# A change to a kernel

A Trainium2 kernel in raw Bass. Each change is traced through the code before it is run; then its result is given, and at the end why.

## The inputs

The reference program's inputs, by name, type and shape:

~~~text
L0_attn_x: float32 [8, 512, 128]
L0_attn_Wq: float32 [128, 128]
L0_attn_bq: float32 [128]
L0_attn_Wk: float32 [128, 128]
L0_attn_bk: float32 [128]
L0_attn_Wv: float32 [128, 128]
L0_attn_bv: float32 [128]
L0_attn_Wo: float32 [128, 128]
L0_attn_bo: float32 [128]
L0_ffn_conv_w: float32 [128, 128, 3]
L0_ffn_conv_b: float32 [128]
L0_ffn_wqkv: float32 [384, 128]
L0_ffn_bqkv: float32 [384]
L0_ffn_wo: float32 [128, 128]
L0_ffn_bo: float32 [128]
L0_ffn_ln1_g: float32 [128]
L0_ffn_ln1_b: float32 [128]
L0_ffn_gate_w: float32 [128, 8]
L0_ffn_gate_b: float32 [8]
L0_ffn_w1: float32 [8, 128, 512]
L0_ffn_b1: float32 [8, 512]
L0_ffn_w2: float32 [8, 512, 128]
L0_ffn_b2: float32 [8, 128]
L0_ffn_ln2_g: float32 [128]
L0_ffn_ln2_b: float32 [128]
~~~

## The kernel

This version passes the check below. Parts that the changes do not touch are left out, as marked.

~~~python
from contextlib import ExitStack
import numpy as np
import concourse.bass as bass
from concourse import mybir
ALU = mybir.AluOpType
ACT = mybir.ActivationFunctionType
AX = mybir.AxisListType
F32 = mybir.dt.float32
F32R = mybir.dt.float32r
BF16 = mybir.dt.bfloat16
B, S, D = 8, 512, 128
H, DH = 16, 8
E, FF = 8, 512
TC = S // 128
FC = FF // 128
G, HG = 4, 4
# ... lines 17 to 25 left out
TICKS = 64
P2_AT = 24
PV_LAG = 5
EXPERTS_AT = 112
DOWN_LAG = 6
# ... lines 31 to 36 left out
    def count(self, per_unit, k):
        return per_unit * self.n + k
def wait(eng, sem, value):
    if isinstance(value, int) and value <= 0:
        return
    eng.wait_ge(sem, value)
def macaron(nc, x, Wq, bq, Wk, bk, Wv, bv, Wo, bo, conv_w, conv_b, wqkv, bqkv, wo, bo2, ln1_g, ln1_b,
            gate_w, gate_b, w1, b1, w2, b2, ln2_g, ln2_b, out):
    with ExitStack() as ctx:
# ... lines 46 to 54 left out
        hid_ps = psum("hid_ps")
        y_ps = psum("y_ps")
        misc = psum("misc")
        w1h, w1l = sb("w1h", [128, E * FF], F32R), sb("w1l", [128, E * FF], F32R)
# ... lines 59 to 91 left out
        x1h, x1l = sb("x1h", [128, S], F32R), sb("x1l", [128, S], F32R)
# ... lines 93 to 116 left out
        dram = [nc.dram_tensor(f"{n}_dram", [3, H, DH, S], BF16).ap() for n in ("q_parts", "k_parts")]
# ... lines 118 to 120 left out
        for n in """
# ... lines 122 to 128 left out
            c_cT c_cTs c_x1 c_x1p c_xn c_xnT c_x1h c_x1f c_x1l gate_out gate_in
            c_gate f_in e_in e_stored m_in m_in2 m_stored c_lg c_gmax c_lg2 c_eg c_gsum c_ginv c_pr c_prT c_prTs
            h_mm h_hi h_full h_lo h_lo_last y_mm y_gated y_acc
            e_T e_t e_zn e_zg e_zb e_x
            m_xn m_xT m_xh m_xl m_q m_mq m_k m_qk m_s m_max m_sc m_ex m_sum m_inv m_wt m_w m_v m_o m_out m_t
            m_x
        """.split():
            assert n not in s, n
            s[n] = sem(n)
        def col(k):
            return cols[:, k:k + 1]
        def chunk(ap, c):
            return ap[:, c * 128:(c + 1) * 128]
        def rows_of(dram, b):
            at = dram[b:b + 1] if isinstance(b, int) else dram[bass.ds(b, 1)]
            return at.rearrange("a (c p) d -> p (a c) d", p=128)
        def chunks(tile):
            return tile[:].rearrange("p (c d) -> p c d", c=TC)
        s["ld_w"] = [sem(f"ld_w{k}") for k in range(GATE_RING)]
        LAST_UNIT = UNITS - 1
# ... lines 149 to 160 stand in the diff
            if back == "mid":
                return MID_FIRST <= i0 < MID_FIRST + B
            return 0 <= i0 - back <= LAST_UNIT
        def wait_misc(pe, tick, i, i0):
            before = [(t, b, n, per, k, 0) for t, b, n, per, k in misc_uses if t < tick]
            earlier = [(t, b, n, per, k, 1) for t, b, n, per, k in misc_uses]
            for t, b, n, per, k, ago in reversed(earlier + before):
                if in_iteration(i0 - ago, b):
                    u = i - ago - (MID_FIRST if b == "mid" else b)
                    name = "a_r1" if n == "a_m3r" else n
                    wait(pe, s[name], per * u + k)
                    return
        def run(eng, iteration):
            for i in (-1, 0, 1):
                iteration(i, i % 2, i)
            for a, b in ((2, MID_FIRST), (MID_FIRST, MID_FIRST + B)):
                with eng.Fori(a, b, 2) as r:
# ... lines 178 to 181 left out
        def walk(i, parity, i0, unit_tick, mid_tick=None):
            for t in range(TICKS):
                if mid_tick and in_iteration(i0, "mid"):
                    mid_tick(t, Unit(i - MID_FIRST, parity), i, i0)
                for back in (2, 1, 0, -1):
                    if in_iteration(i0, back):
                        unit_tick(t + TICKS * back, Unit(i - back, (parity - back) % 2), t, i, i0)
        def staged(k):
            return gate_b128[:, k % GATE_RING, :], s["ld_w"][k % GATE_RING], 16 * (k // GATE_RING + 1)
        def split_of(k):
            if k < E:
                return [w[:, k * FF:(k + 1) * FF] for w in (w1h, w1l)]
            return [w[:, (k - E) * FC:(k - E + 1) * FC, :].rearrange("p f d -> p (f d)") for w in (w2h, w2l)]
        def is_last(T, t, i0):
            return i0 - (T - t) // TICKS == LAST_UNIT
# ... lines 197 to 201 left out
        SPLIT_EVERY = TICKS // (2 * E)
        NM_AT = {17 + 16 * g: g for g in range(G)}
# ... lines 204 to 207 left out
        def _(sp):
            def load(dst, src, name):
                sp.dma_start(dst, src).then_inc(s[name], 16)
# ... lines 211 to 216 left out
            load(vec_rows[V_CONV:V_CONV + 1, :], row(conv_b), "ld_vec")
            load(vec_rows[V_BQ:V_BQ + 2, :], bqkv[0:2 * D].rearrange("(a n) -> a n", a=2), "ld_vec")
            for k, v in ((V_G1, ln1_g), (V_B1, ln1_b), (V_MBQ, bq), (V_MBK, bk), (V_MBV, bv))[0:5]:
                load(vec_rows[k:k + 1, :], row(v), "ld_vec")
            load(vec_rows[V_B2:V_B2 + E, :], b2, "ld_vec")
            load(wqkv_raw, wqkv.rearrange("(j o) i -> o j i", j=3), "ld_qkv")
            load(wo_raw, wo, "ld_wo")
            for k, v in enumerate((Wq, Wk, Wv)):
                load(mws[:, k, :], v, "ld_mid")
            for dst, v in ((bv_b, bqkv[2 * D:3 * D]), (bo_b, bo2), (g2_b, ln2_g),
                           (b2_b, ln2_b), (mbo_b, bo)):
                load(dst[:], v.partition_broadcast(128), "ld_bc")
            load(gb_b[:], gate_b.partition_broadcast(128), "ld_bc")
            load(mwo[:], Wo, "ld_small")
            load(gws[:], gate_w, "ld_small")
            load(stream[B // 2:], x[B // 2:], "ld_x")
            def wait_sp(sem, value):
# ... lines 234 to 240 stand in the diff
                        sp.dma_start(dram[k].rearrange("a h d q -> (h d) a q"), parts[k][:]).then_inc(s["parts_out"], 16)
                if T in LOADS_AT:
                    g = LOADS_AT[T]
                    wait_sp(s["parts_out"], u.count(32, 32))
                    wait_sp(s["a_s2"], (u.n - 1) * 64 + 16 * g + 16)
                    wait_sp(s["pack_zero"], 2)
                    wait_sp(s["pack_in"], u.count(192 * G, 192 * g))
                    hs = slice(g * HG, (g + 1) * HG)
                    for k, packed in ((0, Qp), (1, Kp)):
                        for row, part in enumerate(PART_OF_ROW[k]):
# ... lines 251 to 258 stand in the diff
                        sp.dma_start(Qp[MAX_ROW + part:MAX_ROW + part + 1, g * HG:(g + 1) * HG, :],
                                     m_parts[:, part, :]).then_inc(s["a_m_in"], 16)
                if T == 119:
                    wait_sp(s["c_prTs"], u.count(1, 1))
                    wait_sp(s["gate_in"], u.count(32, 0))
                    sp.dma_start(gate_dram, gateT[:]).then_inc(s["gate_out"], 16)
                for half, at in ((0, 120), (1, 151)):
                    if T == at:
                        es = slice(half * GATE_RING, (half + 1) * GATE_RING)
                        wait_sp(s["gate_out"], u.count(16, 16))
                        wait_sp(s["y_gated"], u.count(8, half * GATE_RING))
                        if i0 < 2:
                            sp.wait_ge(s["set_wl"], 2 * E)
                        wait_sp(s["gate_in"], u.count(32, 16 * half))
                        sp.dma_start(gate_b128[:], gate_dram[es].partition_broadcast(128))\
                            .then_inc(s["gate_in"], 16)
                if T == 18 - TICKS and i0 >= 0:
# ... lines 276 to 281 left out
                        sp.dma_start(chunks(f_xn), rows_of(stream, u.n % B)).then_inc(s["f_in"], 16)
                if T == 180:
                    wait_sp(s["e_stored"], u.count(16, 0))
                    if i0 > MID_FIRST:
                        wait_sp(s["m_stored"], ended_mids(i, i0) * 16 + 16)
                    src = rows_of(x, u.n % B) if i0 < MID_FIRST else rows_of(stream, u.n % B)
                    sp.dma_start(chunks(resid), src).then_inc(s["e_in"], 16)
                if T == 191:
                    wait_sp(s["e_x"], u.count(1, 1))
                    sp.dma_start(rows_of(out, u.n % B), chunks(resid)).then_inc(s["e_stored"], 16)
            def ended_mids(i, i0):
                return i - MID_FIRST + 1 if i0 < MID_FIRST + B else B
            def mid(t, b, i, i0):
                if t == 0:
                    wait_sp(s["e_stored"], (b.n + 1) * 16)
                    wait_sp(s["m_out"], b.count(1, 0))
                    sp.dma_start(chunks(m_xn), rows_of(out, b.n % B)).then_inc(s["m_in"], 16)
# ... lines 299 to 305 stand in the diff
            run(sp, lambda i, p, i0: walk(i, p, i0, tick, mid))
            sp.wait_ge(s["e_stored"], 16 * UNITS)
        @block.gpsimd
        def _(pool):
            pool.memset(ident[:], 0.0).then_inc(s["ident0"], 1)
            pool.wait_ge(s["ident0"], 1)
            pool.affine_select(out=ident[:], in_=ident[:], compare_op=ALU.not_equal, fill=1.0, base=0,
                               pattern=[[-1, 128]], channel_multiplier=1).then_inc(s["ident_ready"], 1)
            pool.memset(Qp[:].bitcast(F32), 0.0).then_inc(s["pack_zero"], 1)
            pool.memset(minus_half[:], -0.5).then_inc(s["heads0"], 1)
            pool.memset(eps_t[:], EPS).then_inc(s["heads0"], 1)
            pool.memset(heads8[:], 1.0).then_inc(s["heads0"], 1)
            pool.wait_ge(s["heads0"], 3)
            blocks = heads8[:].rearrange("p (h d) -> p h d", d=DH)
            pool.affine_select(out=blocks, in_=blocks, compare_op=ALU.is_ge, fill=0.0, base=0,
                               pattern=[[-DH, H], [0, DH]], channel_multiplier=1).then_inc(s["heads1"], 1)
            pool.wait_ge(s["heads1"], 1)
            pool.affine_select(out=blocks, in_=blocks, compare_op=ALU.is_ge, fill=0.0, base=DH - 1,
                               pattern=[[DH, H], [0, DH]], channel_multiplier=-1).then_inc(s["heads_ready"], 1)
            def load_expert(k):
                src = w1[k] if k < E else w2[k - E].rearrange("(f p) d -> p f d", p=128)
                dst, loaded, _ = staged(k)
                if k >= E:
                    dst = dst.rearrange("p (f d) -> p f d", f=FC)
                if k >= GATE_RING:
                    pool.wait_ge(s["set_wl"], k + 1 - GATE_RING)
                pool.dma_start(dst, src).then_inc(loaded, 16)
# ... lines 333 to 336 left out
                wait(pool, s[f"{key}_mv"], n + 1)
                pool.tensor_tensor(ve[:], mv[:, :, 1], eps_t[:], ALU.add).then_inc(s[f"{key}_ve"], 1)
                wait(pool, s[f"{key}_ve"], n + 1)
                pool.tensor_tensor(ve[:], ve[:], minus_half[:], ALU.pow).then_inc(s[f"{key}_rs"], 1)
            def per_chunk(v):
                return v[:].unsqueeze(1).to_broadcast([128, TC, D])
            def tick(T, u, t, i, i0):
                if i0 == 0 and T == t and t % SPLIT_EVERY == 0:
                    k = t // SPLIT_EVERY
                    high, low = split_of(k)
                    pool.wait_ge(s["set_wh"], k + 1)
                    pool.tensor_tensor(low, staged(k)[0], high.bitcast(F32), ALU.subtract).then_inc(s["set_wl"], 1)
                if i0 == 0 and T == t and t % SPLIT_EVERY == 1 and t // SPLIT_EVERY + GATE_RING < 2 * E:
                    load_expert(t // SPLIT_EVERY + GATE_RING)
                if T == 22 - TICKS:
                    inv_std("f", u.n)
                    if i0 < 0:
# ... lines 354 to 360 stand in the diff
                    n = m // 2
                    wait(pool, s["h_hi"], u.count(32, n + 1))
# ... lines 363 to 369 stand in the diff
                    wait(pool, s["y_acc"], u.count(8, e))
                    ya = yacc[u.parity]
                    pool.tensor_tensor(ya[:], ya[:], gated[:], ALU.add).then_inc(s["y_acc"], 1)
                if T == 185:
                    inv_std("e", u.n)
                if T == 187:
                    wait(pool, s["e_zn"], u.count(1, 1))
                    wait(pool, s["g2_half"], 2)
                    pool.tensor_tensor(zn[:].rearrange("p (c d) -> p c d", c=TC),
                                       zn[:].rearrange("p (c d) -> p c d", c=TC), per_chunk(g2_b), ALU.mult)\
                        .then_inc(s["e_zg"], 1)
                    wait(pool, s["e_zg"], u.count(1, 1))
                    pool.tensor_tensor(zn[:].rearrange("p (c d) -> p c d", c=TC),
                                       zn[:].rearrange("p (c d) -> p c d", c=TC), per_chunk(b2_b), ALU.add)\
                        .then_inc(s["e_zb"], 1)
            def mid(t, b, i, i0):
                if t == 4:
                    inv_std("m", b.n)
            run(pool, lambda i, p, i0: walk(i, p, i0, tick, mid))
        @block.scalar
        def _(act):
# ... lines 391 to 398 left out
            def tick(T, u, t, i, i0):
# ... lines 400 to 404 left out
                if T == 26 - TICKS:
                    wait(act, s["f_xT"], u.count(1, 1))
                    wait(act, s["f_conv"], u.count(1, 0))
                    if in_iteration(i0, "mid"):
                        wait(act, s["m_v"], i - MID_FIRST + 1)
                    wait(act, s["zero_v"], 1)
                    act.activation(xh[:, 1:S + 1], misc[:], ACT.Copy).then_inc(s["f_xh"], 1)
                    if i0 < 0:
                        set_up()
                if T == 36 - TICKS:
                    wait(act, s["f_conv"], u.count(1, 1))
                    wait(act, s["f_qk"], u.count(2, 0))
                    act.activation(ch[:], misc[:], ACT.Identity, bias=col(V_CONV)).then_inc(s["f_ch"], 1)
                    wait(act, s["c_x1"], u.n - 1)
                    act.activation(conv[u.parity][:], misc[:], ACT.Identity, bias=col(V_CONV))\
                        .then_inc(s["f_c"], 1)
                for k, at, bias in ((0, 38 - TICKS, V_BQ), (1, 41 - TICKS, V_BK)):
                    if T == at:
                        wait(act, s["f_qk"], u.count(2, k + 1))
# ... lines 424 to 430 stand in the diff
                            act.wait_ge(s["ld_mid"], 48)
                            act.activation(mwh[:], mws, ACT.Copy).then_inc(s["set_mh"], 1)
                if T in NM_AT:
                    g = NM_AT[T]
# ... lines 435 to 442 stand in the diff
                    n, j = divmod(T - P2_AT, HG)
                    wait(act, s["a_s2"], u.count(64, T - P2_AT + 1))
                    wait(act, s["a_pv"], u.count(16, n - 1))
                    act.activation(probs[:, n % 2, j, :], score2[(T - P2_AT) % 2][:], ACT.Exp, scale=SCALE)\
                        .then_inc(s["a_exp"], 1)
                if T - 42 in (0, 16, 32, 48):
                    g = (T - 42) // 16
                    wait(act, s["a_pv"], u.count(16, 4 * g + 4))
                    wait(act, s["a_ctxT"], u.count(4, g))
                    wait(act, s["c_x1"], u.n)
                    act.activation(ctxT[:], ctx_ps[:], ACT.Copy).then_inc(s["a_ctx"], 1)
                if T == 95:
# ... lines 455 to 465 stand in the diff
                    wait(act, s["c_prT"], u.count(1, 1))
                    wait(act, s["gate_out"], u.count(16, 0))
                    act.activation(gateT[:], misc[0:E, :], ACT.Copy).then_inc(s["c_prTs"], 1)
                m = T - EXPERTS_AT
                if 0 <= m < 64 and m % 2 == 0:
                    n = m // 2
                    wait(act, s["h_mm"], u.count(32, n + 1))
                    wait_lo(act, u, n - 1, is_last(T, t, i0))
                    act.activation(hid[:, n % 2, :], hid_ps[:], ACT.Relu, bias=col(n)).then_inc(s["h_full"], 1)
                if T == 183:
                    wait(act, s["e_T"], u.count(1, 1))
                    if i0 < UNITS + 1:
                        wait(act, s["c_xnT"], u.n + 2)
                    act.activation(zn[:], misc[:], ACT.Copy).then_inc(s["e_t"], 1)
            def mid(t, b, i, i0):
                if t == 8:
# ... lines 482 to 484 left out
                if t == 10:
                    wait(act, s["m_q"], b.count(1, 1))
                    act.activation(mq[:], misc[:], ACT.Identity, bias=col(V_MBQ)).then_inc(s["m_mq"], 1)
                if t == 21:
                    wait(act, s["m_sc"], b.count(1, 1))
                    act.activation(m_xn[:], m_xn[:], ACT.Exp, scale=SCALE).then_inc(s["m_ex"], 1)
            def iteration(i, p, i0):
# ... lines 492 to 494 left out
                walk(i, p, i0, tick, mid)
            run(act, iteration)
        @block.vector
        def _(dve):
# ... lines 499 to 534 left out
                    last = dve.bn_aggr(mv[:, c, :], st[:, c, :])
                last.then_inc(s[f"{key}_mv"], 1)
            def normalise(key, n, dst, src, done):
                _, mv, rs, _ = ln[key]
                wait(dve, s[f"{key}_rs"], n + 1)
                for c in range(TC):
                    last = dve.tensor_scalar(chunk(dst, c), src(c), mv[:, c, 0:1], rs[:, c:c + 1],
                                             ALU.subtract, ALU.mult)
                last.then_inc(s[done], 1)
            def tick(T, u, t, i, i0):
                m = T - EXPERTS_AT - 1
                if 0 <= m < 64 and m % 2 == 0:
                    n = m // 2
                    wait(dve, s["h_full"], u.count(32, n + 1))
                    wait(dve, s["y_mm"], u.count(32, n + 1 - RING))
                    dve.tensor_copy(hidh[:, n % RING, :], hid[:, n % 2, :]).then_inc(s["h_hi"], 1)
                    if is_last(T, t, i0):
# ... lines 552 to 558 stand in the diff
                    wait(dve, s["gate_in"], u.count(32, 16 * (e // GATE_RING + 1)))
                    wait(dve, s["y_acc"], u.count(8, e))
                    dve.scalar_tensor_tensor(out=gated[:], in0=y_ps[:], scalar=col(V_B2 + e),
                                             in1=gate_b128[:, e % GATE_RING, :], op0=ALU.add, op1=ALU.mult)\
                        .then_inc(s["y_gated"], 1)
                if T == 184:
                    wait(dve, s["e_t"], u.count(1, 1))
                    moments("e", u.n, lambda c: chunk(zn, c))
                if T == 186:
                    normalise("e", u.n, zn, lambda c: chunk(zn, c), "e_zn")
                if T == 190:
                    wait(dve, s["e_zb"], u.count(1, 1))
                    wait(dve, s["e_in"], u.count(16, 16))
                    dve.tensor_tensor(resid[:], resid[:], zn[:], ALU.add).then_inc(s["e_x"], 1)
                if 0 <= T < 64:
                    h, qc = divmod(T, TC)
                    g = h // HG
                    wait(dve, s["a_s1"], u.count(64, T + 1))
                    if T % 16 == 0:
# ... lines 578 to 590 stand in the diff
                if T in CTX_AT:
                    g = CTX_AT[T]
                    turned = misc[:].rearrange("p (c j r) -> p c j r", c=TC, j=HG)
                    wait(dve, s["a_ctxT"], u.count(4, g + 1))
                    wait(dve, s["c_cT"], u.count(1, 0))
                    dve.reciprocal(rden[:], turned[:, :, :, DH]).then_inc(s["a_rden"], 1)
                    wait(dve, s["a_rden"], u.count(4, g + 1))
# ... lines 598 to 625 stand in the diff
                        .then_inc(s["c_lg"], 1)
                    wait(dve, s["c_lg"], u.count(1, 1))
                    dve.tensor_reduce(gmax[:], lg[:], AX.X, ALU.max).then_inc(s["c_gmax"], 1)
# ... lines 629 to 635 stand in the diff
                    dve.reciprocal(ginv[:], gsum[:]).then_inc(s["c_ginv"], 1)
                    wait(dve, s["c_ginv"], u.count(1, 1))
                    dve.tensor_tensor(gate[u.parity][:], eg[:], ginv[:].unsqueeze(2).to_broadcast([128, TC, E]),
                                      ALU.mult).then_inc(s["c_pr"], 1)
                if T == 21 - TICKS:
                    wait(dve, s["f_in"], u.count(16, 16))
# ... lines 642 to 666 stand in the diff
                        if i0 < 0 and k == 1:
                            set_up_rest()
                if T == 58 - TICKS:
                    wait(dve, s["f_v"], u.count(1, 1))
                    wait(dve, s["a_pv"], (u.n - 1) * 16)
                    dve.tensor_tensor(V[u.parity][:, :, :, 0:DH],
                                      misc[:].rearrange("p (c h d) -> p c h d", c=TC, h=H),
                                      bv_b[:].rearrange("p (h d) -> p h d", h=H).unsqueeze(1)
                                      .to_broadcast([128, TC, H, DH]), ALU.add).then_inc(s["f_vs"], 1)
            def by_offset(ap):
                return ap.rearrange("p (n s r) -> p n r s", n=NSG, r=DIL)
            def over_steps(v):
                return v[:].unsqueeze(3).to_broadcast([128, NSG, DIL, SEG // DIL])
            def mid(t, b, i, i0):
                if t == 3:
                    wait(dve, s["m_in"], b.count(16, 16))
# ... lines 683 to 689 stand in the diff
                    wait(dve, s["m_k"], b.count(1, 1))
                    wait(dve, s["m_mq"], b.count(1, 1))
                    dve.scalar_tensor_tensor(out=mq[:], in0=misc[:], scalar=col(V_MBK), in1=mq[:],
                                             op0=ALU.add, op1=ALU.mult).then_inc(s["m_qk"], 1)
                if t == 20:
                    wait(dve, s["m_s"], b.count(1, 1))
                    dve.tensor_reduce(mmax[:], by_offset(misc[:]), AX.X, ALU.max).then_inc(s["m_max"], 1)
# ... lines 697 to 703 stand in the diff
                    dve.reciprocal(minv[:], msum[:]).then_inc(s["m_inv"], 1)
                    wait(dve, s["m_inv"], b.count(1, 1))
# ... lines 706 to 737 stand in the diff
                pe.wait_ge(s["ld_conv"], 16)
                for j in range(3):
                    last = pe.transpose(turned_conv[:, j * D:(j + 1) * D], conv_raw[:, :, j], ident[:])
                last.then_inc(s["set_cT"], 1)
                pe.wait_ge(s["ld_qkv"], 16)
                for j in range(3):
                    last = pe.transpose(turned_qkv[:, j * D:(j + 1) * D], wqkv_raw[:, j, :], ident[:])
                last.then_inc(s["set_qT"], 1)
                pe.wait_ge(s["ld_wo"], 16)
                pe.transpose(turned_wo[:, 0:D], wo_raw, ident[:]).then_inc(s["set_oT"], 1)
                pe.wait_ge(s["ld_small"], 32)
                pe.wait_ge(s["set_ql"], 1)
            pe.wait_ge(s["ident_ready"], 1)
            def tick(T, u, t, i, i0):
                p = u.parity
                if T == 26 - TICKS:
                    wait_misc(pe, t, i, i0)
# ... lines 755 to 760 left out
                if T == 36 - TICKS:
                    wait_misc(pe, t, i, i0)
                    wait(pe, s["f_xl"], u.count(1, 1))
                    for j in range(3):
                        last = three(misc[:], cwh[:, j, :], cwl[:, j, :], xh[:, j:j + S], xl[:, j:j + S],
                                     start=(j == 0), stop=(j == 2))
                    last.then_inc(s["f_conv"], 1)
                for k, at in ((0, 38 - TICKS), (1, 41 - TICKS)):
                    if T == at:
                        wait_misc(pe, t, i, i0)
                        wait(pe, s["f_cl"], u.count(1, 1))
                        three(misc[:], qkh[:, k, :], qkl[:, k, :], ch[:], cl[:]).then_inc(s["f_qk"], 1)
                if T == 58 - TICKS:
# ... lines 774 to 776 left out
                        last = pe.matmul(chunk(misc, c), chunk(conv[p], c), wvT[:], start=True, stop=True)
                    last.then_inc(s["f_v"], 1)
                if T in NM_AT:
                    g = NM_AT[T]
                    wait_misc(pe, t, i, i0)
                    wait(pe, s["a_max"], u.count(64, 16 * g + 16))
                    pe.transpose(misc[0:HG * TC, 0:128], negmax[:, g % 2, :], ident[:]).then_inc(s["a_nmT"], 1)
                if T in CTX_AT:
                    g = CTX_AT[T]
                    wait_misc(pe, t, i, i0)
                    wait(pe, s["a_ctx"], u.count(4, g + 1))
                    for c in range(TC):
                        last = pe.transpose(chunk(misc, c), chunk(ctxT, c), ident[:])
                    last.then_inc(s["a_ctxT"], 1)
                if T == 95:
                    wait_misc(pe, t, i, i0)
                    wait(pe, s["a_norm"], u.count(4, 4))
# ... lines 794 to 813 stand in the diff
                    last.then_inc(s["c_gate"], 1)
                if T == 118:
                    wait_misc(pe, t, i, i0)
                    wait(pe, s["c_pr"], u.count(1, 1))
                    for c in range(TC):
                        last = pe.transpose(misc[0:E, c * 128:(c + 1) * 128], gate[p][:, c, :], ident[:])
                    last.then_inc(s["c_prT"], 1)
                if T == 183:
                    wait_misc(pe, t, i, i0)
                    wait(pe, s["y_acc"], u.count(8, 8))
                    for c in range(TC):
                        last = pe.transpose(chunk(misc, c), chunk(yacc[p], c), ident[:])
                    last.then_inc(s["e_T"], 1)
                if P2_AT <= T < P2_AT + 64:
                    k = T - P2_AT
                    n, j = divmod(k, HG)
                    g, kc = divmod(n, TC)
# ... lines 831 to 840 left out
                    pe.matmul(score1[T % 2][:], Qp[0:SCORE_ROWS, h, qc * 128:(qc + 1) * 128],
                              Kp[0:SCORE_ROWS, h, :], start=True, stop=True).then_inc(s["a_s1"], 1)
                k = T - P2_AT - PV_LAG
                if 0 <= k < 64 and k % HG == 0:
                    n = k // HG
                    g, kc = divmod(n, TC)
                    wait(pe, s["a_exp"], u.count(64, 4 * n + 4))
                    if n == 0:
                        wait(pe, s["f_vs"], u.count(1, 1))
                        wait(pe, s["zero_v"], 1)
                    if kc == 0:
                        wait(pe, s["a_ctx"], u.count(4, g))
                    for j in range(HG):
                        last = pe.matmul(ctx_ps[32 * j:32 * j + DH + 1, :], V[p][:, kc, g * HG + j, :],
                                         probs[:, n % 2, j, :], start=(kc == 0), stop=(kc == TC - 1))
                    last.then_inc(s["a_pv"], 1)
                m = T - EXPERTS_AT
# ... lines 858 to 869 stand in the diff
                    e, f = divmod(n, FC)
                    wait_lo(pe, u, n + 1, is_last(T, t, i0))
                    if f == 0:
                        wait(pe, s["y_gated"], u.count(8, e))
                        if i0 < 2:
                            wait(pe, s["set_wl"], 2 * E)
                    three(y_ps[:], w2h[:, n, :], w2l[:, n, :], hidh[:, n % RING, :], hidl[:, n % RING, :],
                          start=(f == 0), stop=(f == FC - 1)).then_inc(s["y_mm"], 1)
            def mid(t, b, i, i0):
                if t == 8:
                    wait_misc(pe, t, i, i0)
                    wait(pe, s["m_xn"], b.count(1, 1))
# ... lines 882 to 888 stand in the diff
                        three(misc[:], mwh[:, k, :], mwl[:, k, :], mxh, mxl).then_inc(s[done], 1)
                if t == 20:
# ... lines 891 to 897 stand in the diff
                        last = pe.matmul(chunk(misc, c), chunk(m_xn, c), mwo[:], start=True, stop=True)
                    last.then_inc(s["m_out"], 1)
            run(pe, lambda i, p, i0: walk(i, p, i0, tick, mid))
_INS = ["L0_attn_x", "L0_attn_Wq", "L0_attn_bq", "L0_attn_Wk", "L0_attn_bk", "L0_attn_Wv", "L0_attn_bv",
        "L0_attn_Wo", "L0_attn_bo", "L0_ffn_conv_w", "L0_ffn_conv_b", "L0_ffn_wqkv", "L0_ffn_bqkv", "L0_ffn_wo",
        "L0_ffn_bo", "L0_ffn_ln1_g", "L0_ffn_ln1_b", "L0_ffn_gate_w", "L0_ffn_gate_b", "L0_ffn_w1", "L0_ffn_b1",
        "L0_ffn_w2", "L0_ffn_b2", "L0_ffn_ln2_g", "L0_ffn_ln2_b"]
def kernel(**inputs):
    import concourse.bacc as bacc
    from concourse.bass_utils import run_bass_kernel_spmd
    nc = bacc.Bacc("TRN2", target_bir_lowering=False, num_devices=1)
    arrays, args = {}, []
    for name in _INS:
        a = np.ascontiguousarray(inputs[name])
        arrays[f"in_{name}"] = a
        args.append(nc.dram_tensor(f"in_{name}", a.shape, mybir.dt.from_np(a.dtype), kind="ExternalInput").ap())
    args.append(nc.dram_tensor("out", (B, S, D), F32, kind="ExternalOutput").ap())
    macaron(nc, *args)
    return run_bass_kernel_spmd(nc, [arrays], core_ids=[0]).results[0]["out"]
~~~

## The check

Each version is built for the chip and then run in the instruction-level simulator with its race detector on. The run must end, and the outputs must be finite and agree with the reference within bounds. A version can fail by a data race, a semaphore race, a deadlock, NaN or inf, wrong values, a read of memory that it has not written, or a refusal by the build. The simulator fills memory that was never written with NaN and refuses most reads of bytes that still belong to an earlier tile.

## Change 1, to the kernel above

~~~diff
--- before.py
+++ after.py
@@ -149,12 +149,12 @@
         misc_uses = sorted(
             [(17 + 16 * g - TICKS * b, b, "a_m3r", 4, g + 1) for g, b in ((0, 0), (1, 0), (2, 0), (3, 1))]
             + [(44 + 16 * g - TICKS * b, b, "a_norm", 4, g + 1) for g, b in ((0, 0), (1, 0), (2, 1), (3, 1))]
-            + [(31, 1, "c_cTs", 1, 1), (34, 1, "c_x1p", 1, 1), (46, 1, "c_x1f", 1, 1), (50, 1, "c_lg", 1, 1),
+            + [(31, 1, "c_cTs", 1, 1), (35, 1, "c_x1p", 1, 1), (45, 1, "c_x1h", 1, 1), (51, 1, "c_lg", 1, 1),
                (54, 1, "c_prTs", 1, 1), (55, 2, "e_t", 1, 1)]
             + [(26, -1, "f_xl", 1, 1), (36, -1, "f_cl", 1, 1), (38, -1, "f_r1", 2, 1), (41, -1, "f_r1", 2, 2),
                (58, -1, "f_vs", 1, 1)]
             + [(8, "mid", "m_xl", 1, 1), (10, "mid", "m_mq", 1, 1), (14, "mid", "m_qk", 1, 1),
-               (20, "mid", "m_sc", 1, 1), (23, "mid", "m_o", 1, 1), (27, "mid", "m_t", 1, 1)],
+               (20, "mid", "m_sc", 1, 1), (24, "mid", "m_o", 1, 1), (29, "mid", "m_t", 1, 1)],
             key=lambda use: use[0])
         assert len({use[0] for use in misc_uses}) == len(misc_uses)
         def in_iteration(i0, back):
@@ -234,7 +234,7 @@
                 wait(sp, sem, value)
                 sp.sem_inc(s["held_sp"], 1)
             def tick(T, u, t, i, i0):
-                for k, at in ((0, 40 - TICKS), (1, 43 - TICKS)):
+                for k, at in ((0, 42 - TICKS), (1, 45 - TICKS)):
                     if T == at:
                         wait_sp(s["f_p3"], u.count(2, k + 1))
                         wait_sp(s["pack_in"], u.count(192 * G, 0))
@@ -251,8 +251,8 @@
                             sp.dma_start(packed[row * DH:(row + 1) * DH, hs, :],
                                          dram[k][part, hs, :, :].rearrange("h d q -> d h q"))\
                                 .then_inc(s["pack_in"], 16)
-                if T - 2 in NM_AT:
-                    g = NM_AT[T - 2]
+                if T - 4 in NM_AT:
+                    g = NM_AT[T - 4]
                     wait_sp(s["a_m3"], u.count(4, g + 1))
                     wait_sp(s["pack_zero"], 2)
                     for part in range(3):
@@ -299,7 +299,7 @@
                 if t == 20:
                     wait_sp(s["e_stored"], (i - 2) * 16)
                     sp.dma_start(chunks(resid), rows_of(out, b.n % B)).then_inc(s["m_in2"], 16)
-                if t == 30:
+                if t == 33:
                     wait_sp(s["m_x"], b.count(1, 1))
                     sp.dma_start(rows_of(stream, b.n % B), chunks(resid)).then_inc(s["m_stored"], 16)
             sp.sem_inc(s["m_stored"], 16)
@@ -354,7 +354,7 @@
                         pool.wait_ge(s["ld_bc"], 16 * 6)
                         pool.tensor_scalar(g2_b[:], g2_b[:], 0.5, None, ALU.mult).then_inc(s["g2_half"], 1)
                         pool.tensor_scalar(b2_b[:], b2_b[:], 0.5, None, ALU.mult).then_inc(s["g2_half"], 1)
-                if T == 100:
+                if T == 101:
                     inv_std("c", u.n)
                 m = T - EXPERTS_AT - 1
                 if 0 <= m < 64 and m % 2 == 0 and not is_last(T, t, i0):
@@ -363,7 +363,7 @@
                     wait(pool, s["y_mm"], u.count(32, n + 1 - RING))
                     pool.tensor_tensor(hidl[:, n % RING, :], hid[:, n % 2, :], hidh[:, n % RING, :].bitcast(F32),
                                        ALU.subtract).then_inc(s["h_lo"], 1)
-                m = T - EXPERTS_AT - DOWN_LAG - 7
+                m = T - EXPERTS_AT - DOWN_LAG - 8
                 if 0 <= m < 64 and m % 8 == 0:
                     e = m // 8
                     wait(pool, s["y_gated"], u.count(8, e + 1))
@@ -424,7 +424,7 @@
                         wait(act, s["parts_out"], u.count(32, 0))
                         act.activation(parts[k][:, 0, :], misc[:], ACT.Identity, bias=col(bias))\
                             .then_inc(s["f_p1"], 1)
-                    if T == at + 1:
+                    if T == at + 2:
                         wait(act, s["f_r1"], u.count(2, k + 1))
                         act.activation(parts[k][:, 1, :], rest[:], ACT.Copy).then_inc(s["f_p2"], 1)
                         if i0 < 0 and k == 1:
@@ -435,8 +435,8 @@
                     wait(act, s["a_nmT"], u.count(4, g + 1))
                     wait(act, s["a_m_in"], u.count(48 * G, 48 * g))
                     act.activation(m_parts[:, 0, :], misc[0:HG * TC, 0:128], ACT.Copy).then_inc(s["a_m1"], 1)
-                if T - 1 in NM_AT:
-                    g = NM_AT[T - 1]
+                if T - 2 in NM_AT:
+                    g = NM_AT[T - 2]
                     wait(act, s["a_r1"], u.count(4, g + 1))
                     act.activation(m_parts[:, 1, :], m_rest[:], ACT.Copy).then_inc(s["a_m2"], 1)
                 if P2_AT <= T < P2_AT + 64:
@@ -455,11 +455,11 @@
                     wait(act, s["c_cT"], u.count(1, 1))
                     act.activation(ctxT[:], misc[:], ACT.Copy).then_inc(s["c_cTs"], 1)
                 if T == 110:
-                    wait(act, s["c_xnT"], u.count(1, 1))
+                    wait(act, s["c_x1f"], u.count(1, 1))
                     wait(act, s["h_mm"], u.count(32, 0))
                     act.activation(x1h[:], misc[:], ACT.Identity, bias=col(V_B1), scale=col(V_G1))\
                         .then_inc(s["c_x1h"], 1)
-                if T == 115:
+                if T == 116:
                     wait(act, s["c_lg2"], u.count(1, 1))
                     act.activation(eg[:], lg2[:], ACT.Exp).then_inc(s["c_eg"], 1)
                 if T == 118:
@@ -552,7 +552,7 @@
                         wait(dve, s["h_hi"], u.count(32, n + 1))
                         dve.tensor_tensor(hidl[:, n % RING, :], hid[:, n % 2, :],
                                           hidh[:, n % RING, :].bitcast(F32), ALU.subtract).then_inc(s["h_lo_last"], 1)
-                m = T - EXPERTS_AT - DOWN_LAG - 6
+                m = T - EXPERTS_AT - DOWN_LAG - 7
                 if 0 <= m < 64 and m % 8 == 0:
                     e = m // 8
                     wait(dve, s["y_mm"], u.count(32, 4 * e + 4))
@@ -578,13 +578,13 @@
                         wait(dve, s["a_nmT"], u.count(4, g - 1))
                     dve.tensor_reduce(negmax[:, g % 2, T % 16:T % 16 + 1], score1[T % 2][:], AX.X, ALU.max,
                                       negate=True).then_inc(s["a_max"], 1)
-                if T in NM_AT:
-                    g = NM_AT[T]
+                if T - 1 in NM_AT:
+                    g = NM_AT[T - 1]
                     wait(dve, s["a_m1"], u.count(4, g + 1))
                     dve.tensor_tensor(m_rest[:], misc[0:HG * TC, 0:128], m_parts[:, 0, :], ALU.subtract)\
                         .then_inc(s["a_r1"], 1)
-                if T - 1 in NM_AT:
-                    g = NM_AT[T - 1]
+                if T - 3 in NM_AT:
+                    g = NM_AT[T - 3]
                     wait(dve, s["a_m2"], u.count(4, g + 1))
                     dve.tensor_tensor(m_parts[:, 2, :], m_rest[:], m_parts[:, 1, :], ALU.subtract)\
                         .then_inc(s["a_m3"], 1)
@@ -598,28 +598,28 @@
                     dve.tensor_tensor(ctxs[:, :, g * HG:(g + 1) * HG, :], turned[:, :, :, 0:DH],
                                       rden[:].unsqueeze(3).to_broadcast([128, TC, HG, DH]), ALU.mult)\
                         .then_inc(s["a_norm"], 1)
-                if T == 98:
+                if T == 99:
                     wait(dve, s["c_x1"], u.count(1, 1))
                     wait(dve, s["e_x"], u.n - 1)
                     dve.tensor_tensor(x1n[:].rearrange("p (c d) -> p c d", c=TC),
                                       misc[:].rearrange("p (c d) -> p c d", c=TC),
                                       bo_b[:].unsqueeze(1).to_broadcast([128, TC, D]), ALU.add)\
                         .then_inc(s["c_x1p"], 1)
-                if T == 99:
+                if T == 100:
                     wait(dve, s["c_x1p"], u.count(1, 1))
                     moments("c", u.n, lambda c: chunk(x1n, c))
-                if T == 101:
+                if T == 102:
                     normalise("c", u.n, x1n, lambda c: chunk(x1n, c), "c_xn")
-                if T == 110:
-                    wait(dve, s["c_x1h"], u.count(1, 1))
+                if T == 109:
+                    wait(dve, s["c_xnT"], u.count(1, 1))
                     wait(dve, s["e_T"], u.n - 1)
                     dve.tensor_scalar(yacc[u.parity][:], misc[:], col(V_G1), col(V_B1), ALU.mult, ALU.add)\
                         .then_inc(s["c_x1f"], 1)
                 if T == 111:
-                    wait(dve, s["c_x1f"], u.count(1, 1))
+                    wait(dve, s["c_x1h"], u.count(1, 1))
                     dve.tensor_tensor(x1l[:], yacc[u.parity][:], x1h[:].bitcast(F32), ALU.subtract)\
                         .then_inc(s["c_x1l"], 1)
-                if T == 114:
+                if T == 115:
                     wait(dve, s["c_gate"], u.count(1, 1))
                     dve.tensor_tensor(lg[:], misc[:, 0:TC * E].rearrange("p (c e) -> p c e", c=TC),
                                       gb_b[:].unsqueeze(1).to_broadcast([128, TC, E]), ALU.add)\
@@ -629,7 +629,7 @@
                     wait(dve, s["c_gmax"], u.count(1, 1))
                     dve.tensor_tensor(lg2[:], lg[:], gmax[:].unsqueeze(2).to_broadcast([128, TC, E]),
                                       ALU.subtract).then_inc(s["c_lg2"], 1)
-                if T == 116:
+                if T == 117:
                     wait(dve, s["c_eg"], u.count(1, 1))
                     dve.tensor_reduce(gsum[:], eg[:], AX.X, ALU.add).then_inc(s["c_gsum"], 1)
                     wait(dve, s["c_gsum"], u.count(1, 1))
@@ -642,25 +642,25 @@
                     moments("f", u.n, lambda c: chunk(f_xn, c))
                 if T == 23 - TICKS:
                     normalise("f", u.n, f_xn, lambda c: chunk(f_xn, c), "f_xn")
-                if T == 26 - TICKS:
+                if T == 27 - TICKS:
                     wait(dve, s["f_xh"], u.count(1, 1))
                     dve.tensor_tensor(xl[:, 1:S + 1], misc[:], xh[:, 1:S + 1].bitcast(F32), ALU.subtract)\
                         .then_inc(s["f_xl"], 1)
                     if i0 < 0:
                         set_up()
-                if T == 36 - TICKS:
+                if T == 37 - TICKS:
                     wait(dve, s["f_c"], u.count(1, 1))
                     dve.scalar_tensor_tensor(out=cl[:], in0=misc[:], scalar=col(V_CONV),
                                              in1=ch[:].bitcast(F32), op0=ALU.add, op1=ALU.subtract)\
                         .then_inc(s["f_cl"], 1)
                 for k, at, bias in ((0, 38 - TICKS, V_BQ), (1, 41 - TICKS, V_BK)):
-                    if T == at:
+                    if T == at + 1:
                         wait(dve, s["f_p1"], u.count(2, k + 1))
                         wait(dve, s["f_p3"], u.count(2, k))
                         dve.scalar_tensor_tensor(out=rest[:], in0=misc[:], scalar=col(bias),
                                                  in1=parts[k][:, 0, :], op0=ALU.add, op1=ALU.subtract)\
                             .then_inc(s["f_r1"], 1)
-                    if T == at + 1:
+                    if T == at + 3:
                         wait(dve, s["f_p2"], u.count(2, k + 1))
                         dve.tensor_tensor(parts[k][:, 2, :], rest[:], parts[k][:, 1, :], ALU.subtract)\
                             .then_inc(s["f_p3"], 1)
@@ -683,7 +683,7 @@
                     moments("m", b.n, lambda c: chunk(m_xn, c))
                 if t == 5:
                     normalise("m", b.n, m_xn, lambda c: chunk(m_xn, c), "m_xn")
-                if t == 8:
+                if t == 9:
                     wait(dve, s["m_xh"], b.count(1, 1))
                     dve.tensor_tensor(mxl, misc[:], mxh.bitcast(F32), ALU.subtract).then_inc(s["m_xl"], 1)
                 if t == 14:
@@ -697,7 +697,7 @@
                     wait(dve, s["m_max"], b.count(1, 1))
                     dve.tensor_tensor(by_offset(m_xn[:]), by_offset(misc[:]), over_steps(mmax), ALU.subtract)\
                         .then_inc(s["m_sc"], 1)
-                if t == 22:
+                if t == 23:
                     wait(dve, s["m_ex"], b.count(1, 1))
                     dve.tensor_reduce(msum[:], by_offset(m_xn[:]), AX.X, ALU.add).then_inc(s["m_sum"], 1)
                     wait(dve, s["m_sum"], b.count(1, 1))
@@ -706,32 +706,34 @@
                     wait(dve, s["mask_ready"], 1)
                     dve.tensor_tensor(mwt[:], minv[:], dil_mask[:].unsqueeze(1).to_broadcast([128, NSG, DIL]),
                                       ALU.mult).then_inc(s["m_wt"], 1)
-                if t == 22:
+                if t == 24:
                     wait(dve, s["m_wt"], b.count(1, 1))
                     dve.tensor_tensor(by_offset(m_xn[:]), by_offset(m_xn[:]), over_steps(mwt), ALU.mult)\
                         .then_inc(s["m_w"], 1)
-                if t == 23:
+                if t == 25:
                     wait(dve, s["m_v"], b.count(1, 1))
                     wait(dve, s["m_w"], b.count(1, 1))
                     dve.scalar_tensor_tensor(out=m_xn[:], in0=misc[:], scalar=col(V_MBV), in1=m_xn[:],
                                              op0=ALU.add, op1=ALU.mult).then_inc(s["m_o"], 1)
-                if t == 27:
+                if t == 30:
                     wait(dve, s["m_out"], b.count(1, 1))
                     dve.tensor_tensor(mq[:].rearrange("p (c d) -> p c d", c=TC),
                                       misc[:].rearrange("p (c d) -> p c d", c=TC),
                                       mbo_b[:].unsqueeze(1).to_broadcast([128, TC, D]), ALU.add)\
                         .then_inc(s["m_t"], 1)
-                if t == 29:
+                if t == 32:
                     wait(dve, s["m_t"], b.count(1, 1))
                     wait(dve, s["m_in2"], b.count(16, 16))
                     dve.tensor_tensor(resid[:], resid[:], mq[:], ALU.add).then_inc(s["m_x"], 1)
             run(dve, lambda i, p, i0: walk(i, p, i0, tick, mid))
         @block.tensor
         def _(pe):
-            def three(dst, hi, lo, rhi, rlo, start=True, stop=True):
+            def three(dst, hi, lo, rhi, rlo, start=True, stop=True, before_rlo=None):
                 pe.matmul(dst, hi, rhi, start=start, stop=False)
-                pe.matmul(dst, hi, rlo, start=False, stop=False)
-                return pe.matmul(dst, lo, rhi, start=False, stop=stop)
+                pe.matmul(dst, lo, rhi, start=False, stop=False)
+                if before_rlo:
+                    wait(pe, *before_rlo)
+                return pe.matmul(dst, hi, rlo, start=False, stop=stop)
             def set_up():
                 pe.wait_ge(s["ld_vec"], 16 * (E + 8))
                 pe.transpose(turned_vec[:, 0:NV], vec_rows, ident[0:NV, 0:NV]).then_inc(s["set_vT"], 1)
@@ -794,20 +796,20 @@
                     for c in range(TC):
                         last = pe.transpose(chunk(misc, c), ctxs[:, c, :, :].rearrange("p h d -> p (h d)"), ident[:])
                     last.then_inc(s["c_cT"], 1)
-                if T == 98:
+                if T == 99:
                     wait_misc(pe, t, i, i0)
                     wait(pe, s["c_cTs"], u.count(1, 1))
                     for c in range(TC):
                         pe.matmul(chunk(misc, c), chunk(ctxT, c), woT[:], start=True, stop=False)
                         last = pe.matmul(chunk(misc, c), chunk(conv[p], c), ident[:], start=False, stop=True)
                     last.then_inc(s["c_x1"], 1)
-                if T == 110:
+                if T == 109:
                     wait_misc(pe, t, i, i0)
                     wait(pe, s["c_xn"], u.count(1, 1))
                     for c in range(TC):
                         last = pe.transpose(chunk(misc, c), chunk(x1n, c), ident[:])
                     last.then_inc(s["c_xnT"], 1)
-                if T == 114:
+                if T == 115:
                     wait_misc(pe, t, i, i0)
                     for c in range(TC):
                         last = pe.matmul(misc[:, c * E:(c + 1) * E], chunk(yacc[p], c), gws[:], start=True, stop=True)
@@ -858,12 +860,13 @@
                 if 0 <= m < 64 and m % 2 == 0:
                     n = m // 2
                     if n == 0:
-                        wait(pe, s["c_x1l"], u.count(1, 1))
+                        wait(pe, s["c_x1h"], u.count(1, 1))
                     if i0 < 2:
                         wait(pe, s["set_wl"], E)
                     wait(pe, s["h_full"], u.count(32, n))
                     w = slice(n * 128, (n + 1) * 128)
-                    three(hid_ps[:], w1h[:, w], w1l[:, w], x1h[:], x1l[:]).then_inc(s["h_mm"], 1)
+                    three(hid_ps[:], w1h[:, w], w1l[:, w], x1h[:], x1l[:],
+                          before_rlo=(s["c_x1l"], u.count(1, 1)) if n == 0 else None).then_inc(s["h_mm"], 1)
                 m = T - EXPERTS_AT - DOWN_LAG
                 if 0 <= m < 64 and m % 2 == 0:
                     n = m // 2
@@ -882,7 +885,7 @@
                     for c in range(TC):
                         last = pe.transpose(chunk(misc, c), chunk(m_xn, c), ident[:])
                     last.then_inc(s["m_xT"], 1)
-                for k, at, done in ((0, 10, "m_q"), (1, 14, "m_k"), (2, 23, "m_v")):
+                for k, at, done in ((0, 10, "m_q"), (1, 14, "m_k"), (2, 24, "m_v")):
                     if t == at:
                         wait_misc(pe, t, i, i0)
                         wait(pe, s["m_xl"], b.count(1, 1))
@@ -891,7 +894,7 @@
                     wait_misc(pe, t, i, i0)
                     wait(pe, s["m_qk"], b.count(1, 1))
                     pe.matmul(misc[:], heads8[:], mq[:], start=True, stop=True).then_inc(s["m_s"], 1)
-                if t == 27:
+                if t == 29:
                     wait_misc(pe, t, i, i0)
                     wait(pe, s["m_o"], b.count(1, 1))
                     for c in range(TC):
~~~

### Trace

1. The diff in order.
   - `misc_uses`: 34→35 (`c_x1p`), 46→45 (released by `c_x1h`), 50→51 (`c_lg`), mid 23→24 and 27→29.
   - SP: parts-out to 42/45, `m_parts` out to NM+4, `m_stored` to t=33.
   - Pool: `inv_std("c")` 101, `y_acc` at 126+8e.
   - ACT: `f_p2` at+2, `a_m2` NM+2, `x1h` waits `c_x1f`, `eg` 116.
   - DVE: `y_gated` 125+8e, `a_r1` NM+1, `a_m3` NM+3, `c_x1p` 99, moments 100, normalise 102, `c_x1f` 109 waiting `c_xnT`, `x1l` waiting `c_x1h`, `c_lg` 115, `gsum` 117, `f_xl` 27, `f_cl` 37, `f_r1` at+1, `f_p3` at+3, mid ticks 9/23/24/25/30/32.
   - PE: `three` reordered with `before_rlo`; `c_x1` 99, `c_xnT` 109, `c_gate` 115, mid 24 and 29; the first expert waits `c_x1h`.

2. Does the `misc` table still match the PE? Its t values are 1, 8, 10, 12, 14, 17, 20, 24, 26, 28, 29, 31, 33, 35, 36, 38, 41, 44, 45, 49, 51, 54, 55, 58, 60: 25 distinct values, so the assert holds. PE sites: T=99 gives t=35 back 1, 109 gives 45, 115 gives 51, mid 24 and 29. All agree.

3. Does each release come before the PE's next use? `wait_misc` blocks the PE at the next use, so the release must sit at a tick that needs no later PE work.
   - Use 1 (`a_r1` at DVE t=2) before 8; 8 (`m_xl` at 9) before 10; 17 (`a_r1` at 18) before 20; 24 (`m_o` at 25) before 26; 26 (`f_xl` at 27) before 28.
   - 29 (`m_t` at 30) before 31; 33 (`a_r1` at 34) before 35; 35 (`c_x1p` at 35) before 36; 36 (`f_cl` at 37) before 38; 38 (`f_r1` at 39) before 41; 41 (`f_r1` at 42) before 44.
   - 45 (`c_x1h` at ACT t=46) before 49; 49 (`a_r1` at 50) before 51; 51 (`c_lg` at 51) before 54.

   On DVE t=27, back 0 runs before back -1 and waits `a_s1` for T=27, which the PE issues at t=27, ahead of 28. The same holds at 37 against 38 and 42 against 44. No cycle.

4. The swapped x1 chain. DVE T=109 waits `c_xnT` and writes `yacc`. ACT T=110 waits `c_x1f` and reads the same `misc` bank. Could the two readers collide? The Trainium skill's PSUM page says even two reads by different engines in one bank × quadrant collide. `wait(act, s["c_x1f"], u.count(1, 1))` serialises them. ACT lacks a direct `c_xnT` wait, but `c_x1f` implies it. The table releases on `c_x1h`, the later reader.

5. `x1l` reads `yacc`, which the DVE itself wrote. Here this same-engine read needs a wait or an explicit drain. `wait(dve, s["c_x1h"], ...)` supplies it through ACT's wait on `c_x1f`. Overwriting `x1l` from the previous unit: `c_x1h` was preceded by `h_mm` ≥ 32n, so every old read is finished. That `h_mm` comes at PE t=46 back 2 (T=174), after PE t=45 and before t=48; no cycle.

6. `three` with `before_rlo`. The first h matmul needs `x1h` (wait `c_x1h`), the second `w1l` and `x1h`, and the third `x1l` after `c_x1l`. For n=0 the wait sits between the second and third. It is met at DVE t=47 while the PE is at t=48. Later n follow in PE order after that wait. The start flag is on the first matmul and stop on the last; no other group uses `hid_ps` between. In y, `wait_lo` stays ahead of all three.

7. `c_gate` at T=115 reads `yacc` with no direct `c_x1f` wait; in the old table use 46 was released by `c_x1f`. Now `wait_misc` at 51 waits `a_r1` of use 49, and the PE waited `c_x1h` at 49. In the drain iterations where use 49 is absent, the search falls to use 45, `c_x1h`, which implies `c_x1f`. Closed on both paths.

8. Gate softmax: DVE 115 `c_lg2`, ACT 116 `eg`, DVE 117 `c_pr`, PE 118 `c_prT`, ACT 118, SP 119. The h block at DVE 115 (n=1) precedes the `c_gate` wait and needs `h_full` 2 from ACT 114. At DVE 117 (n=2) it needs ACT 116. Both are available.

9. Down projection. For expert e the PE ends at T=124+8e; DVE gates at 125+8e; PE's next f=0 is at 126+8e and waits `y_gated` e+1. Met. Pool adds at 126+8e. Last trip e=7: DVE 181, Pool 182, PE `e_T` 183 waits `y_acc` 8. Across units: the previous unit's DVE 181 is t=53, and the next unit's PE T=118 is t=54. SP 151 waits `y_gated` 4, from DVE 149. In range.

10. Max rows: PE/ACT 17, DVE 18, ACT 19, DVE 20, SP 21, pass two from 24; g=3 gives 65..69 against 72. `m_rest` is rewritten 16 ticks later, after `a_m3` on the same DVE, and `a_m1` waits on `a_m_in`, which follows `a_m3`. Ordered.

11. Parts: k=0 `f_p1` 38, `f_r1` 39, `f_p2` 40, `f_p3` 41, SP 42; k=1 41, 42, 43, 44, SP 45. `f_r1` for k=1 waits `f_p3` of k=0, so `rest` is safe. Could the group 0 load stand on SP before 45 and wait `parts_out` 32? `LOADS_AT` is left out. A value of 43-TICKS or 44-TICKS would hang; no printed line shows that.

12. x1 and norm: PE/DVE 99, moments 100, Pool 101, DVE 102, PE 109. ACT's conv write at t=36 waits `c_x1` of unit i-1, issued at PE t=35. Fine. `zn` at t=55 waits `c_xnT` from t=45.

13. Mid: ACT exp 21, DVE sums 23, `m_w` 24, PE `m_v` 24, DVE `m_o` 25, PE `m_out` 29, DVE 30 and 32, SP 33. ACT t=26 waits `m_v` before overwriting `xh`; the PE issued it at 24. `resid`: loaded t=20, added 32, stored 33, reloaded t=52 after a wait on `m_stored`. Each step keeps its semaphore.

14. `set_up` on DVE moves to t=27 and the rest to t=44, with i0<0, where the PE's next uses are 36 and 58. The bodies are mostly left out; order on each engine is kept.

15. Forecast: no fault is found on the printed lines. The riskiest new access is the `x1l`/`yacc`/`misc` chain at T=109 to 112, closed by ACT's wait on `c_x1f` and by `before_rlo`. A hang through the unseen `LOADS_AT` remains as residual doubt.

Verdict before the run: it passes the check (chance of passing: 88 in 100).

### Result

The version passed the check.

## Why change 1 passed

A near version deadlocked:

~~~text
DeadlockException: Deadlock detected!
simulate(): machine quiescent with 37 timeline(s) still parked — deadlock:
  core 0 I-12124: parked on SemWait { wait: SyncWait { sync_type: semaphore, id: 170, ant_name: Some("a_r1"), wait_mode: sem_ge_imm, wait_value: Some(7), wait_reg: None }, receive_overhead_ns: 29 }
  core 0 I-1708: parked on SemWait { wait: SyncWait { sync_type: semaphore, id: 209, ant_name: Some("h_hi"), wait_mode: sem_ge_imm, wait_value: Some(2), wait_reg: None }, receive_overhead_ns: 35 }
[cut]
~~~

From that version to this one:

~~~diff
--- before.py
+++ after.py
@@ -150,5 +150,5 @@
             [(17 + 16 * g - TICKS * b, b, "a_m3r", 4, g + 1) for g, b in ((0, 0), (1, 0), (2, 0), (3, 1))]
             + [(44 + 16 * g - TICKS * b, b, "a_norm", 4, g + 1) for g, b in ((0, 0), (1, 0), (2, 1), (3, 1))]
-            + [(31, 1, "c_cTs", 1, 1), (35, 1, "c_x1p", 1, 1), (45, 1, "c_x1h", 1, 1), (50, 1, "c_lg", 1, 1),
+            + [(31, 1, "c_cTs", 1, 1), (35, 1, "c_x1p", 1, 1), (45, 1, "c_x1h", 1, 1), (51, 1, "c_lg", 1, 1),
                (54, 1, "c_prTs", 1, 1), (55, 2, "e_t", 1, 1)]
             + [(26, -1, "f_xl", 1, 1), (36, -1, "f_cl", 1, 1), (38, -1, "f_r1", 2, 1), (41, -1, "f_r1", 2, 2),
@@ -460,5 +460,5 @@
                     act.activation(x1h[:], misc[:], ACT.Identity, bias=col(V_B1), scale=col(V_G1))\
                         .then_inc(s["c_x1h"], 1)
-                if T == 115:
+                if T == 116:
                     wait(act, s["c_lg2"], u.count(1, 1))
                     act.activation(eg[:], lg2[:], ACT.Exp).then_inc(s["c_eg"], 1)
@@ -620,5 +620,5 @@
                     dve.tensor_tensor(x1l[:], yacc[u.parity][:], x1h[:].bitcast(F32), ALU.subtract)\
                         .then_inc(s["c_x1l"], 1)
-                if T == 114:
+                if T == 115:
                     wait(dve, s["c_gate"], u.count(1, 1))
                     dve.tensor_tensor(lg[:], misc[:, 0:TC * E].rearrange("p (c e) -> p c e", c=TC),
@@ -630,5 +630,5 @@
                     dve.tensor_tensor(lg2[:], lg[:], gmax[:].unsqueeze(2).to_broadcast([128, TC, E]),
                                       ALU.subtract).then_inc(s["c_lg2"], 1)
-                if T == 116:
+                if T == 117:
                     wait(dve, s["c_eg"], u.count(1, 1))
                     dve.tensor_reduce(gsum[:], eg[:], AX.X, ALU.add).then_inc(s["c_gsum"], 1)
@@ -810,5 +810,5 @@
                         last = pe.transpose(chunk(misc, c), chunk(x1n, c), ident[:])
                     last.then_inc(s["c_xnT"], 1)
-                if T == 114:
+                if T == 115:
                     wait_misc(pe, t, i, i0)
                     for c in range(TC):
~~~

The easiest place to break was the gate use of `misc`, because `a_r1` moved one tick later, to `if T - 1 in NM_AT`. For group 2 it is now issued on the vector engine at t=50.

In the near version the gate product also stood at T=114, which is t=50. There `wait_misc` made the tensor engine wait for the release of use 49, `a_r1` at 4·1+3 = 7. `walk` takes `for back in (2, 1, 0, -1)`, so the vector engine met unit 0's `wait(dve, s["c_gate"], ...)` (back 1) before unit 1's `a_r1` (back 0). `c_gate` needed `a_r1`, and `a_r1` stood behind the wait for `c_gate`.

The message shows `a_r1` parked at 7 and `h_hi` at 2. The second fits a vector engine stopped at t=50, since unit 0's second `h_hi` comes at T=115. The message does not name the engines, so the pairing is likely.

Here the table entry `(51, 1, "c_lg", 1, 1)` and both `T == 115` lines put the gate at t=51, after `a_r1` at t=50. In the kernel before the change, `a_r1` ran at t=49 and the gate at t=50. The deciding rule comes from the code: each engine runs its ticks in `walk` order, and a release must precede any wait on that engine that depends on it.

On a chip. No chip run of this version is shown, and a pass in the simulator leaves that open.

The trace in hindsight. The forecast was right. Step 3 decided it: "49 (`a_r1` at 50) before 51" is exactly the relation that the near version lacked. The step compares ticks and discusses order inside a tick only at 27, 37 and 42; it never names the back-1-before-back-0 order at t=50 that makes 51 necessary. Recounted: 25 distinct uses, gating at 125+8e up to 181, parts at 38 to 45, and maxima at 17 to 21 all hold. Step 11's doubt about `LOADS_AT` rested on left-out lines, as did step 14's `set_up` bodies; the pass settles both for the simulator.

To carry over. When a release of a shared PSUM bank moves a tick later in a software-pipelined schedule, check the next use's consumer on the releasing engine. If both fall in one tick, the order in which units are walked decides whether they deadlock.
